# A change to a kernel

A Trainium2 kernel in raw Bass. Each change is traced through the code before it is run; then its result is given, and at the end why.

## The inputs

From the reference program:

~~~python
kernel_name = 'mk_prb_d1_jaxref_r8_f93c16'
~~~

The reference program's inputs, by name, type and shape:

~~~text
L0_attn_hidden_states: float32 [32, 256, 128]
L0_attn_Wq: float32 [128, 768]
L0_attn_Wk: float32 [128, 768]
L0_attn_Wv: float32 [128, 1536]
L0_attn_Wg: float32 [128, 1536]
L0_attn_Wo: float32 [1536, 128]
L0_attn_conv_q: float32 [768, 4]
L0_attn_conv_k: float32 [768, 4]
L0_attn_conv_v: float32 [1536, 4]
L0_attn_Wgk: float32 [128, 12]
L0_attn_Wb: float32 [128, 12]
L0_attn_b_b: float32 [12]
L0_attn_A_log: float32 [12]
L0_attn_dt_bias: float32 [12]
L0_attn_g_norm_weight: float32 [128]
L0_ffn_w_gate: float32 [352, 128]
L0_ffn_w_up: float32 [352, 128]
L0_ffn_w_down: float32 [128, 352]
~~~

## The kernel

This version passes the check below. Parts that the changes do not touch are left out, as marked.

~~~python
import concourse.bass as bass
from concourse import mybir
from contextlib import ExitStack
F32 = mybir.dt.float32
BF16 = mybir.dt.bfloat16
U32 = mybir.dt.uint32
ALU = mybir.AluOpType
ACT = mybir.ActivationFunctionType
AX = mybir.AxisListType
P = 128
NH = 12
DK = 64
NP = NH // 2
TAPS = 4
I = 352
QB = 16
BLK = 32
NBL = P // BLK
NG = 3
GH = NH // NG
GU = 8
PIECES = 4
KEEP = ((("ZBr", 0, 1), ("XQ0", 0, 1)), (("ZB", 0, 1), ("QK", 2, 1)), (("ZBr", 0, 1), ("QKt", 2, 1)), (("QK", 2, 1), ("FU", 0, 1)), (("GPr", 0, 0), ("OG", 0, 0)), (("GPr", 1, 0), ("OG", 1, 0)), (("GPr", 2, 0), ("OG", 2, 0)), (("GPr", 3, 0), ("OG", 3, 0)), (("GPr", 4, 0), ("OG", 4, 0)), (("GPr", 5, 0), ("OG", 5, 0)))
WEIGHTS_FROM, WEIGHTS_TO = ("ZBr", 0), ("QKt", 2)
ORDER = (
    ("VT", 2, 0), ("LN", 0, 1), ("LN2", 0, 1), ("VT", 5, 0), ("VTr", 2, 0), ("XN", 0, 1), ("XNr", 0, 1),
    ("QK", 0, 1), ("ZB", 0, 1), ("ZBr", 0, 1), ("QK", 1, 1), ("QKr", 0, 1), ("ZBe", 0, 1), ("QK", 2, 1),
    ("QKt", 0, 1), ("QKr", 1, 1), ("ZBg", 0, 1), ("LANEP", 3, 0), ("DDg", 0, 1), ("STORE", 0, 0), ("QKs", 0, 1),
    ("QK", 3, 1), ("VT", 4, 0), ("QKr", 2, 1), ("VP", 0, 1), ("QKt", 1, 1), ("QKs", 1, 1), ("QKt", 2, 1),
    ("QKr", 3, 1), ("VTr", 5, 0), ("VTr", 4, 0), ("DD", 0, 1), ("FETCH", 0, 0), ("VPr", 0, 1), ("QKs", 2, 1),
    ("QT", 0, 1), ("QTr", 0, 1), ("QKt", 3, 1), ("MT", 0, 0), ("QN", 0, 1), ("QT", 1, 1), ("QTr", 1, 1),
    ("MT", 1, 0), ("QT", 2, 1), ("DDg", 1, 1), ("DD", 1, 1), ("QTr", 2, 1), ("QKs", 3, 1), ("DDr", 0, 1),
    ("GC", 0, 1), ("MY", 0, 0), ("DDg", 2, 1), ("MYr", 0, 0), ("XQ0", 0, 1), ("QN", 1, 1), ("VP", 1, 1),
    ("GCr", 0, 1), ("QK", 4, 1), ("MZ", 0, 0), ("DDr", 1, 1), ("DD", 2, 1), ("QKr", 4, 1), ("MZr", 0, 0),
    ("DDg", 3, 1), ("DDr", 2, 1), ("MY2", 0, 0), ("MY", 1, 0), ("QKt", 4, 1), ("QT", 3, 1), ("VP", 2, 1),
    ("MYr", 1, 0), ("VPr", 1, 1), ("MY2r", 0, 0), ("VPr", 2, 1), ("QTr", 3, 1), ("MZ", 1, 0), ("MT", 2, 0),
    ("SSr", 0, 1), ("MY", 2, 0), ("MZr", 1, 0), ("DD", 3, 1), ("MYr", 2, 0), ("DDr", 3, 1), ("QN", 2, 1),
    ("MX", 1, 0), ("MZ2r", 0, 0), ("CJ", 0, 1), ("QK", 5, 1), ("SE", 3, 0), ("VPt", 1, 1), ("MY2r", 1, 0),
    ("QKs", 4, 1), ("MZ", 2, 0), ("GR", 0, 1), ("VPt", 2, 1), ("VPt", 0, 1), ("GRr", 0, 1), ("GRr", 1, 1),
    ("QKr", 5, 1), ("DDg", 4, 1), ("SE", 4, 0), ("MZr", 2, 0), ("GR", 1, 1), ("QKt", 5, 1), ("XQ0", 1, 1),
    ("QT", 4, 1), ("SE", 5, 0), ("SO", 5, 0), ("QKs", 5, 1), ("DD", 4, 1), ("QTr", 4, 1), ("GRr", 2, 1),
    ("MX", 2, 0), ("QT", 5, 1), ("QTr", 5, 1), ("QN", 3, 1), ("MY2r", 2, 0), ("MZ2r", 1, 0), ("SO", 6, 0),
    ("SSr", 1, 1), ("QN", 4, 1), ("GRr", 3, 1), ("SE", 6, 0), ("GR", 2, 1), ("GR", 3, 1), ("CJ", 1, 1),
    ("QN", 5, 1), ("DDr", 4, 1), ("SO", 7, 0), ("GRr", 4, 1), ("DDg", 5, 1), ("SE", 7, 0), ("SSr", 2, 1),
    ("DD", 5, 1), ("GRr", 5, 1), ("DDr", 5, 1), ("XQ", 0, 1), ("GRr", 6, 1), ("GRr", 7, 1), ("SO", 8, 0),
    ("XQr", 0, 1), ("CJ", 2, 1), ("SE", 8, 0), ("GR", 4, 1), ("GRr", 8, 1), ("SQ", 8, 0), ("VPs", 0, 1),
    ("GR", 5, 1), ("GRr", 9, 1), ("GRr", 10, 1), ("SQ", 9, 0), ("MZ2", 2, 0), ("GRr", 11, 1), ("SE", 9, 0),
    ("LOUT", 0, 1), ("SO", 9, 0), ("XR", 0, 0), ("SQ", 10, 0), ("FU", 0, 1), ("SE", 10, 0), ("SO", 10, 0),
    ("FU", 1, 1), ("LLOAD", 0, 1), ("FUr", 0, 1), ("MZ2r", 2, 0), ("FUm", 0, 1), ("FUr", 1, 1), ("SQ", 11, 0),
    ("FUm", 1, 1), ("VPs", 1, 1), ("OS", 0, 0), ("SO", 11, 0), ("SE", 11, 0), ("GP", 0, 0), ("SQ", 12, 0),
    ("SE", 12, 0), ("HQ", 0, 1), ("SO", 12, 0), ("GPr", 0, 0), ("HQ", 1, 1), ("LANEP", 0, 1), ("SE", 13, 0),
    ("SO", 13, 0), ("SQ", 13, 0), ("SQ", 14, 0), ("VT", 0, 1), ("SE", 14, 0), ("SO", 14, 0), ("OG", 0, 0),
    ("GP", 1, 0), ("SQ", 15, 0), ("OS", 1, 0), ("SE", 15, 0), ("SO", 15, 0), ("HQ", 2, 1), ("GPr", 1, 0),
    ("VP", 3, 1), ("LANEP", 1, 1), ("SE", 16, 0), ("VPr", 3, 1), ("SO", 16, 0), ("OT", 0, 0), ("GP", 2, 0),
    ("OG", 1, 0), ("SQ", 16, 0), ("SQ", 17, 0), ("VPs", 2, 1), ("SE", 17, 0), ("VT", 1, 1), ("VPr", 4, 1),
    ("OTr", 0, 0), ("VP", 4, 1), ("VTr", 0, 1), ("VPt", 3, 1), ("SO", 17, 0), ("VPs", 3, 1), ("OT", 1, 0),
    ("VPt", 4, 1), ("SO", 18, 0), ("SE", 18, 0), ("VP", 5, 1), ("GP", 3, 0), ("SQ", 18, 0), ("GPr", 2, 0),
    ("VTr", 1, 1), ("YO", 0, 0), ("OG", 2, 0), ("OTr", 1, 0), ("OS", 2, 0), ("GPr", 3, 0), ("WO", 0, 0),
    ("OT", 2, 0), ("OG", 3, 0), ("WO", 1, 0), ("OSQ", 0, 0), ("GP", 4, 0), ("GP", 5, 0), ("KT", 0, 1),
    ("OTr", 2, 0), ("GPr", 4, 0), ("VPr", 5, 1), ("VPs", 4, 1), ("OG", 4, 0), ("KTr", 0, 1), ("OT", 3, 0),
    ("OTr", 3, 0), ("GPr", 5, 0), ("OT", 4, 0), ("WO", 2, 0), ("OG", 5, 0), ("WO", 3, 0), ("OTr", 4, 0),
    ("OT", 5, 0), ("WO", 4, 0), ("OTr", 5, 0), ("VPt", 5, 1), ("WO", 5, 0), ("VT", 3, 1), ("YOr", 0, 0),
    ("HQ", 3, 1), ("HT", 0, 1), ("LANEP", 2, 1), ("HTr", 0, 1), ("VPs", 5, 1), ("HT", 1, 1), ("HTr", 1, 1),
    ("KT", 1, 1), ("VTr", 3, 1), ("KTr", 1, 1),
)
def steps_of_an_iteration():
    return list(ORDER)
RING = ("MY", "MZ", "MY2", "MX", "MZ2", "XN", "ZB", "GC", "DD", "QK", "QT", "GR", "KT", "VP", "VT", "GP", "XQ", "FU", "HT", "OT", "YO")
TAKES = {"FU": 2, "MX": 2, "GR": 2}
NRING = 6
READER = {"QK": "QKt", "VP": "VPt", "GP": "OG", ("FU", 1): "FUm"}
def reader_of(kind, a, j):
    if kind == "GR":
        return "GRr", 2 * a + j
    if kind == "MX":
        return ("MY2r", a) if j == 0 else ("MZ2r", a - 1)
    return READER.get((kind, j), READER.get(kind, kind + "r")), a
# ... lines 78 to 80 left out
    for kind, a, off in steps:
        free += frees.pop((kind, a), [])
        if kind not in RING:
# ... lines 84 to 93 left out
def build(nc, x, Wq, Wk, Wv, Wg, Wo, conv_q, conv_k, conv_v, Wgk, Wb, b_b, A_log, dt_bias, gnorm,
          w_gate, w_up, w_down, out, NB):
    T = x.shape[1]
    NT = T // P
    NU = NT * NH
    KD, VD = NH * DK, NH * P
    LANES = NBL * NU
# ... lines 101 to 105 left out
    with ctx:
        def sb(name, shape, dt=F32):
            return ctx.enter_context(nc.sbuf_tensor(name, shape, dt))
        def sem(name):
            return ctx.enter_context(nc.semaphore(name))
# ... lines 111 to 143 left out
        sp = sb("sp", [P, NT, NH])
        eb1 = sb("eb1", [P, NT, NH])
        beta = sb("beta", [P, NT, NH])
        g = sb("g", [P, NT, NH])
        eGR = sb("eGR", [P, 2, NU])
        negG2 = sb("negG2", [P, 2, NU])
        sse = sb("sse", [P, 2, NT, NH])
        rinv = sb("rinv", [P, NU])
        cj = sb("cj", [P, NU])
        sqk = sb("sqk", [P, NU])
        bq2 = sb("bq2", [P, 2, NU])
        kr = sb("kr", [P, NH])
# ... lines 156 to 160 left out
        eG2 = sb("eG2", [P, 2, NU])
        UP = sb("UP", [P, 2, NU, 2, P])
        Kt = sb("Kt", [P, NH, DK])
        V = sb("V", [P, NT, NH, P])
        laneA = sb("laneA", [P, BLK, BLK])
        laneT = sb("laneT", [P, 256])
        Ys = sb("Ys", [P, GU, BLK])
        N64 = sb("N64", [P, 2, GU, 2, BLK])
        Y2s = sb("Y2s", [P, GU, DK])
        eps0 = sb("eps0", [P, 5, P])
        eps1 = sb("eps1", [P, 2, P])
# ... lines 172 to 179 left out
        NQ = NT * I
# ... lines 181 to 189 left out
        R = [ctx.enter_context(nc.psum_tensor(f"ring{b}", [P, 512], F32)) for b in range(NRING)]
        BE = ctx.enter_context(nc.psum_tensor("bank_e", [P, 512], F32))
        BO = ctx.enter_context(nc.psum_tensor("bank_o", [P, 512], F32))
# ... lines 193 to 219 left out
        s_lout = sem("lanes_written")
        s_solved = sem("lanes_solved")
        s_xc = sem("inverses_fetched")
        s_xcd = sem("inverses_turned")
        s_be = sem("e_products")
        s_er = sem("e_read")
        s_bo = sem("o_products")
# ... lines 227 to 241 left out
        def cnt(i, per, n):
            return i * per + n
        def hold(eng):
            eng.sem_inc(s_held, 1)
        def split(eng, *sems):
            if len(set(id(s) for s in sems)) < len(sems):
                hold(eng)
        def zero(i):
            return isinstance(i, int) and i == 0
        def full(kind, a, j=0):
            return ring_full[ring[kind, a, j][0]]
        def read(kind, a, j=0):
            return ring_read[ring[kind, a, j][0]]
        def rv(i, kind, a, j=0):
            b, off, alone, n = ring[kind, a, j]
            it = i - off
            if isinstance(it, int) and it == -1:
                return alone + 1
            if isinstance(it, int) and it == NB - 1:
                n = alone
            return it * ring_uses[2][b] + (ring_uses[1][b] + n + 1)
        def bank(kind, a, j=0):
            return R[ring[kind, a, j][0]]
        def y2(a):
            return ("MX", a, 0) if a else ("MY2", 0, 0)
        def z2(a):
            return ("MX", a + 1, 1) if a < NG - 1 else ("MZ2", a, 0)
        def of(it):
            for kind, a, off in steps:
                if isinstance(it, int) and not 0 <= it + off < NB:
                    continue
                side[0] = (parity[0] + off) % 2
                yield kind, a, it + off
        parity, side = [0], [0]
        def run(eng, iteration):
            for it in (-1, 0):
                parity[0] = it % 2
                iteration(it)
            with eng.Fori(1, NB - 2, 2) as it:
                for n in range(2):
                    parity[0] = (1 + n) % 2
                    iteration(it + n)
            parity[0] = (NB - 1) % 2
            iteration(NB - 1)
        def kq():
            return KQ2[:, par(), :, :, :]
        def par():
            return side[0]
        def tri(u):
            return UP[:, par(), u, 0, :]
        def att(u):
            return UP[:, par(), u, 1, :]
        def corner(a):
            return N64[:, (par() + a) % 2, :, :, :]
        def decay(a):
            return gm[:, (2 * par() + a) % 4, :, :, :]
        def bc(ap, axis, n):
            v = ap.unsqueeze(axis)
            shape = list(v.shape)
            shape[axis] = n
            return v.broadcast_to(shape)
        def krows(h):
            return slice(DK * (h % 2), DK * (h % 2) + DK)
        def stage(k, lag):
            h = k - lag
            return h if 0 <= h < NH else None
        VT_DVE = (1,)
        E_SLOTS = list(range(3, NH + 7))
        O_SLOTS = list(range(5, NH + 7))
        x_v = x.rearrange("b (t p) d -> b p t d", p=P)
        out_v = out.rearrange("b (t p) d -> b p t d", p=P)
        to_lanes, from_lanes = (
            nc.dram_tensor(way, [NBL, NU, BLK, BLK], F32, kind="Internal").ap()
            for way in ("to_lanes", "from_lanes"))
        def units(a):
            return slice(GU * a, GU * (a + 1))
        wraw = UP[:, 1, 0:3, :, :].rearrange("p u k n -> p (u k) n")
        block = ctx.enter_context(nc.Block())
        @block.sync
        def _(sp):
# ... lines 322 to 343 left out
            def iteration(it):
                for kind, a, i in of(it):
# ... lines 346 to 356 left out
                    if kind == "LOUT":
                        sp.wait_ge(read("GR", NP - 1, 1), rv(i, "GR", NP - 1, 1))
                        if not zero(i):
                            hold(sp)
                            sp.wait_ge(s_lin, i * 16)
                        for q in range(NBL):
                            r = slice(BLK * q, BLK * q + BLK)
                            sp.dma_start(to_lanes[q].rearrange("u j i -> j u i"), UP[r, par(), :, 0, r]).then_inc(s_diag, 16)
                    if kind == "LLOAD":
                        sp.wait_ge(s_diag, cnt(i, 1, 1) * 16 * NBL)
                        if not zero(i):
                            hold(sp)
                            sp.wait_ge(s_lout, i * 16)
                        sp.dma_start(laneA[0:LANES, :, :].rearrange("l j i -> l (j i)"),
                                     to_lanes.rearrange("q u j i -> (q u) (j i)")).then_inc(s_lin, 16)
                    if kind == "STORE":
                        sp.wait_ge(s_solved, cnt(i, 1, 1))
                        if not zero(i):
                            hold(sp)
                            sp.wait_ge(s_xc, i * 16 * NBL)
                        sp.dma_start(from_lanes.rearrange("q u j i -> (q u) (j i)"),
                                     laneA[0:LANES, :, :].rearrange("l j i -> l (j i)")).then_inc(s_lout, 16)
                    if kind == "FETCH":
                        sp.wait_ge(s_lout, cnt(i, 1, 1) * 16)
                        for q in range(NBL):
                            r = slice(BLK * q, BLK * q + BLK)
                            sp.dma_start(UP[r, par(), :, 0, r], from_lanes[q].rearrange("u j i -> j u i")).then_inc(s_xc, 16)
            run(sp, iteration)
            sp.wait_ge(s_out, 16 * NB)
        @block.gpsimd
        def _(pool):
            nc.gpsimd.memset(wraw, 0.0).then_inc(s_setp, 1)
            nc.gpsimd.memset(ident[:, :], 0.0)
            nc.gpsimd.memset(ones[:, :], 1.0)
            nc.gpsimd.memset(negm[:, :, :], -30000.0)
            nc.gpsimd.memset(mhalf[:, :], -0.5)
            nc.gpsimd.memset(phalf[:, :], 0.5)
            nc.gpsimd.memset(N64[:, :, :, :, :], 0.0)
            nc.gpsimd.memset(Sb[:, :, :], 0.0).then_inc(s_setp, 1)
            pool.wait_ge(s_setp, 2)
            nc.gpsimd.affine_select(out=ident[:, :], in_=ident[:, :], compare_op=ALU.not_equal, fill=1.0,
                                    base=0, pattern=[[-1, P]], channel_multiplier=1)
# ... lines 399 to 402 left out
            nc.gpsimd.affine_select(out=negm[:, :, :], in_=negm[:, :, :], compare_op=ALU.is_gt, fill=0.0,
                                    base=0, pattern=[[0, 4], [-1, P]], channel_multiplier=1)
            nc.gpsimd.tensor_copy(identb[:, :], ones[:, :]).then_inc(s_ids, 1)
            pool.wait_ge(s_ids, 1)
            nc.gpsimd.tensor_copy(identb[:, :], ident[:, :]).then_inc(s_setp, 1)
            chain = [0, 0, 0]
            def iteration(it):
# ... lines 410 to 413 left out
                def link(ins):
                    chain[1] += 1
                    ins.then_inc(s_pch, 1)
                    pool.wait_ge(s_pch, i0 * base + chain[1])
                for kind, a, i in of(it):
# ... lines 419 to 438 left out
                    if kind == "LANEP":
                        A = laneA[0:LANES, :, :]
                        if a == 0:
                            pool.wait_ge(s_lin, cnt(i, 1, 1) * 16)
                            hold(pool)
                            link(nc.gpsimd.memset(A.rearrange("l j i -> l (j i)")[:, 0:BLK * BLK:BLK + 1], 1.0))
# ... lines 445 to 451 left out
                            link(nc.gpsimd.tensor_tensor(w, w, t, ALU.add))
                        if a == PIECES - 1:
                            pool.sem_inc(s_solved, 1)
                    if kind == "OS":
                        pool.wait_ge(s_ov, cnt(i, 3, a + 1))
                        uq = slice(4 * a, 4 * a + 4)
                        nc.gpsimd.tensor_tensor(out=rO[:, :, uq], in0=ov[:, :, uq],
                                                in1=mhalf[:, 0:8].rearrange("p (t h) -> p t h", t=NT),
                                                op=ALU.pow).then_inc(s_ro, 1)
            def counted(it):
                iteration(it)
                if isinstance(it, int) and it == -1:
                    chain[0] = chain[1]
                if isinstance(it, int) and it == 0:
                    chain[2] = chain[1] - chain[0]
            run(pool, counted)
        @block.scalar
        def _(act):
# ... lines 470 to 472 left out
            def iteration(it):
# ... lines 474 to 477 left out
                def link(ins):
                    chain[1] += 1
                    ins.then_inc(s_ach, 1)
                    act.wait_ge(s_ach, i0 * base + chain[1])
                for kind, a, i in of(it):
# ... lines 483 to 496 left out
                    if kind == "XN":
                        nc.scalar.activation(xnT[:, par(), :], b[:, 0:T], ACT.Copy).then_inc(read("XN", 0), 1)
                    if kind == "ZBe":
                        act.wait_ge(s_z, cnt(i, 1, 1))
# ... lines 501 to 503 left out
                        link(nc.scalar.activation(ez[:, :, :], nabs[:, :, :], ACT.Exp))
                        nc.scalar.activation(lz[:, :, :], ez[:, :, :], ACT.Ln, bias=1.0).then_inc(s_ez, 1)
                    if kind == "GC":
                        nc.scalar.activation(eGR[:, :, :].rearrange("p a u -> p (a u)"), b[:, 0:2 * NU],
                                             ACT.Exp).then_inc(read("GC", 0), 1)
                    if kind == "DD":
                        nc.scalar.activation(decay(a).rearrange("p h t n -> p (h t n)"), b[:, :], ACT.Exp)\
                          .then_inc(read("DD", a), 1)
                    if kind == "QK":
                        KQ = kq()
# ... lines 514 to 517 left out
                    if kind == "QKs":
                        KQ = kq()
                        act.wait_ge(read("QK", a), rv(i, "QK", a))
                        nc.scalar.activation(KQ[:, a, :, :], KQ[:, a, :, :], ACT.Silu).then_inc(s_kq, 1)
                    if kind == "QT":
# ... lines 523 to 615 left out
            def out_squares(i, h):
                act.wait_ge(s_er, cnt(i, len(E_SLOTS), E_SLOTS.index(h + 7) + 1))
                act.wait_ge(s_or, cnt(i, len(O_SLOTS), O_SLOTS.index(h + 7) + 1))
                if h or not zero(i):
                    act.wait_ge(s_osum, cnt(i, NH, h))
                for t in range(NT):
                    ins = nc.scalar.activation(junk[:, t, :], V[:, t, h, :], ACT.Square,
                                               accum_out=ssO[:, t, h:h + 1])
                ins.then_inc(s_osum, 1)
            def counted(it):
                iteration(it)
                if isinstance(it, int) and it == -1:
                    chain[0] = chain[1]
                if isinstance(it, int) and it == 0:
                    chain[2] = chain[1] - chain[0]
            run(act, counted)
        @block.vector
        def _(dve):
            total = [0]
            def setup_link(ins):
                total[0] += 1
                ins.then_inc(s_dch, 1)
                dve.wait_ge(s_dch, total[0])
            def quantise(part, dst, src, n, link):
                nb = n // QB
                v, c = qv[:, 0:n], qc[:, 0:n]
                by = lambda ap: ap.rearrange("p (b e) -> p b e", e=QB)
                if part == 0:
                    link(nc.vector.tensor_reduce(qm[:, 0:nb], by(src), AX.X, ALU.max, apply_absolute_value=True))
                    link(nc.vector.tensor_scalar(qs[:, 0:nb], qm[:, 0:nb], 1.0 / 6.0, 1e-12, ALU.mult, ALU.max))
                    link(nc.vector.reciprocal(qr[:, 0:nb], qs[:, 0:nb]))
                    link(nc.vector.tensor_scalar(qr[:, 0:nb], qr[:, 0:nb], 1.0 - 2.0 ** -23, None, ALU.mult))
                    link(nc.vector.tensor_tensor(by(v), by(src), bc(qr[:, 0:nb], 2, QB), ALU.mult))
                if part == 1:
                    link(nc.vector.tensor_scalar(c.bitcast(U32), v.bitcast(U32), 0x7F800000, None, ALU.bitwise_and))
                    link(nc.vector.tensor_scalar(c, c, 1.0, 1.5 * 2.0 ** 22, ALU.max, ALU.mult))
                if part == 2:
                    link(nc.vector.tensor_tensor(v, v, c, ALU.add))
                    link(nc.vector.tensor_tensor(v, v, c, ALU.subtract))
                if part == 3:
                    return nc.vector.tensor_tensor(by(dst), by(v), bc(qs[:, 0:nb], 2, QB), ALU.mult)
# ... lines 657 to 661 left out
            def feed_forward_weights(link):
                for n in range(2):
                    src = wraw[:, 3 * n:3 * n + 3, :].rearrange("p c k -> p (c k)")
                    for part in range(4):
                        ins = quantise(part, src, src, 3 * P, link)
                    link(ins)
                dn = hs[:, :, :].rearrange("p t i -> p (t i)")[:, 0:I]
                for part in range(4):
                    ins = quantise(part, dn, dn, I, link)
                link(ins)
                dve.sem_inc(s_setd, 1)
            def turned_weights(link):
                dve.wait_ge(s_sett, 1)
                nc.vector.tensor_copy(wgu[:, 0, :], BO[:, 0:I])
                link(nc.vector.tensor_copy(wgu[:, 1, :], BE[:, 0:I]))
                dve.sem_inc(s_setd, 1)
                dve.wait_ge(s_sett, 2)
                nc.vector.tensor_copy(wd[:, 0:2, :], BE[:, 0:2 * P])
                link(nc.vector.tensor_copy(wd[0:I - 2 * P, 2, :], BE[0:I - 2 * P, 2 * P:3 * P]))
                dve.sem_inc(s_setd, 1)
            chain = [0, total[0], 0]
            def iteration(it):
# ... lines 684 to 687 left out
                def link(ins):
                    chain[1] += 1
                    ins.then_inc(s_dch, 1)
                    dve.wait_ge(s_dch, i0 * base + chain[1])
                def taps(acc, src, wt, last):
                    before = chain[1]
                    for s in range(1, TAPS):
                        for n in range(2):
                            if s > 1:
                                dve.wait_ge(s_dch, i0 * base + before + 2 * (s - 2) + n + 1)
                            ins = nc.vector.scalar_tensor_tensor(
                                acc[:, n, s:T], src[:, n * T:n * T + T - s], wt(n)[:, TAPS - 1 - s:TAPS - s],
                                acc[:, n, s:T], ALU.mult, ALU.add)
                            if s < TAPS - 1:
                                chain[1] += 1
                                ins.then_inc(s_dch, 1)
                    ins.then_inc(last, 1)
                for kind, a, i in of(it):
# ... lines 706 to 727 left out
                        dve.sem_inc(read("ZB", 0), 1)
# ... lines 729 to 739 left out
                    if kind == "CJ":
                        uq = slice(GH * a, GH * a + GH)
                        th = lambda ap: ap.rearrange("p (t h) -> p t h", t=NT)[:, :, uq]
                        if a == 0:
                            dve.wait_ge(read("GC", 0), rv(i, "GC", 0))
                            nc.vector.tensor_copy(eG2[:, par(), :], eGR[:, 0, :])
                            nc.vector.tensor_scalar(negG2[:, par(), :], eGR[:, 0, :], -1.0, None, ALU.mult)
                        dve.wait_ge(s_sse, cnt(i, NG, a + 1))
                        link(nc.vector.reciprocal(th(rinv[:, :]), sse[:, 0, :, uq]))
                        link(nc.vector.scalar_tensor_tensor(th(cj[:, :]), th(rinv[:, :]), -1.0, beta[:, :, uq], ALU.mult, ALU.mult))
                        nc.vector.tensor_scalar(th(bq2[:, par(), :]), sse[:, 1, :, uq], 1e-5 * DK, None, ALU.mult)
                        link(nc.vector.scalar_tensor_tensor(kr[:, uq], cj[:, uq], -1.0, eGR[:, 1, uq], ALU.mult, ALU.mult))
                    if kind == "QKt":
                        dve.wait_ge(s_tap, cnt(i, NP, a + 1))
                        taps(kq()[:, a, :, :], b, lambda n: ckq[:, n, a, :], read("QK", a))
                    if kind == "QN":
                        dve.wait_ge(read("QT", a), rv(i, "QT", a))
                        nc.vector.tensor_reduce(ssr[:, :, :, 2 * a:2 * a + 2],
                                                sq[:, a % 4, :, :].rearrange("p (w t n) d -> p w t n d", w=2, t=NT),
                                                AX.X, ALU.add).then_inc(s_sums, 1)
                    if kind == "SSr":
                        dve.wait_ge(s_sums, cnt(i, NP, 2 * a + 2))
                        nc.vector.tensor_scalar(sse[:, :, :, 4 * a:4 * a + 4], ssr[:, :, :, 4 * a:4 * a + 4],
                                                1e-6, None, ALU.add).then_inc(s_sse, 1)
                    if kind == "VPt":
                        dve.wait_ge(s_vtap, cnt(i, 6, a + 1))
                        taps(vc[:, a, :, :], b, lambda n: cvv[:, 2 * a + n, :], read("VP", a))
# ... lines 767 to 805 left out
                    if kind == "HQ":
                        hf = hs[:, :, :].rearrange("p t i -> p (t i)")
                        if a == 0:
                            dve.wait_ge(read("FU", 1, 1), rv(i, "FU", 1, 1))
                        ins = quantise(a, hf, hf, NQ, link)
                        if a == 3:
                            ins.then_inc(s_hq, 1)
                    if kind == "MT":
                        if a == 0:
                            dve.wait_ge(s_xc, cnt(i, 1, 1) * 16 * NBL)
                        if a == 2 or not zero(i):
                            dve.wait_ge(full(*y2((a - 2) % NG)), rv(i if a == 2 else i - 1, *y2((a - 2) % NG)))
                        for q in range(3):
                            r = slice(BLK * q, BLK * q + BLK)
                            ins = nc.vector.transpose(corner(a)[r, :, q % 2, :], UP[r, par(), units(a), 0, r])
                        ins.then_inc(s_xcd, 1)
                    if kind == "FUm":
                        dve.wait_ge(read("FU", a, 0), rv(i, "FU", a, 0))
                        dve.wait_ge(full("FU", a, 1), rv(i, "FU", a, 1))
                        nc.vector.tensor_tensor(hs[:, a, :], hs[:, a, :], bank("FU", a, 1)[:, 0:I], ALU.mult)\
                          .then_inc(read("FU", a, 1), 1)
                    if kind == "SO":
                        if a in O_SLOTS:
# ... lines 829 to 868 left out
                        dve.sem_inc(read("YO", 0), 1)
                        dve.sem_inc(s_yr, 1)
            def counted(it):
                iteration(it)
                if isinstance(it, int) and it == -1:
                    chain[0] = chain[1]
                if isinstance(it, int) and it == 0:
                    chain[2] = chain[1] - chain[0]
            run(dve, counted)
        @block.tensor
        def _(pe):
# ... lines 880 to 899 left out
            def iteration(it):
                def take(kind, a, j=0):
                    before = rv(i, kind, a, j) - 1
                    if not zero(before):
                        pe.wait_ge(read(kind, a, j), before)
                    return bank(kind, a, j)
                def y2_product(b, a, n):
                    return mm(b[DK:P, n * DK:(n + 1) * DK], tri(GU * a + n)[0:DK, DK:P],
                              corner(a)[0:DK, n, :, :].rearrange("p s n -> p (s n)"), start=True, stop=True)
                def z2_product(b, a, n):
                    return mm(b[0:DK, n * DK:(n + 1) * DK], Y2s[DK:P, n, :], tri(GU * a + n)[DK:P, DK:P],
                              start=True, stop=True)
                for kind, a, i in of(it):
# ... lines 913 to 959 left out
                    if kind == "GR":
                        even, odd = take("GR", a, 0), take("GR", a, 1)
                        KQ = kq()
# ... lines 963 to 1002 left out
                    if kind == "FU":
                        pe.wait_ge(read("XQ", 0), rv(i, "XQ", 0))
                        for j in range(2):
                            split(pe, read("XQ", 0), read("FU", a, j))
                            b = take("FU", a, j)
                            mm(b[:, 0:I], xqT[:, a * P:(a + 1) * P], wgu[:, j, :], start=True, stop=True)\
                                .then_inc(full("FU", a, j), 1)
                    if kind == "HT":
                        b = take("HT", a)
                        pe.wait_ge(s_hq, cnt(i, 1, 1))
                        for c in range(3):
                            m = min(P, I - c * P)
                            ins = nc.tensor.transpose(b[0:m, c * P:c * P + P], hs[:, a, c * P:c * P + m], ident[:, :])
                        ins.then_inc(full("HT", a), 1)
                    if kind == "MY":
                        b = take("MY", a)
                        pe.wait_ge(s_xcd, cnt(i, NG, a + 1))
                        hold(pe)
                        for n in range(GU):
                            u = GU * a + n
                            for q in (0, 2):
                                r, o = slice(BLK * q, BLK * q + BLK), slice(BLK * (q + 1), BLK * (q + 2))
                                ins = mm(b[o, n * BLK:(n + 1) * BLK], tri(u)[r, o], corner(a)[r, n, 0, :], start=True, stop=True)
                        ins.then_inc(full("MY", a), 1)
                    if kind == "MZ":
                        b = take("MZ", a)
                        split(pe, read("MZ", a), read("MY", a))
                        pe.wait_ge(read("MY", a), rv(i, "MY", a))
                        hold(pe)
                        for n in range(GU):
                            u = GU * a + n
                            c, r1, r3 = slice(n * BLK, (n + 1) * BLK), slice(BLK, 2 * BLK), slice(3 * BLK, 4 * BLK)
                            mm(b[0:BLK, c], Ys[r1, n, :], tri(u)[r1, r1], start=True, stop=True)
                            mm(b[2 * BLK:3 * BLK, c], Ys[r3, n, :], tri(u)[r3, r3], start=True, stop=True)
                            ins = mm(b[r1, c], tri(u)[r1, r1], Ys[r1, n, :], start=True, stop=True)
                        ins.then_inc(full("MZ", a), 1)
                    if kind == "MY2":
                        b = take("MY2", a)
                        split(pe, read("MY2", a), read("MZ", a))
                        pe.wait_ge(read("MZ", a), rv(i, "MZ", a))
                        hold(pe)
                        for n in range(GU):
                            ins = y2_product(b, a, n)
                        ins.then_inc(full("MY2", a), 1)
                    if kind == "MX":
                        y, z = take("MX", a, 0), take("MX", a, 1)
# ... lines 1049 to 1096 left out
                    if kind == "SO":
                        if a in O_SLOTS:
# ... lines 1099 to 1102 left out
                            KQ = kq()
# ... lines 1104 to 1141 left out
_INS = ["L0_attn_hidden_states", "L0_attn_Wq", "L0_attn_Wk", "L0_attn_Wv", "L0_attn_Wg", "L0_attn_Wo",
# ... lines 1143 to 1145 left out
def kernel(**inputs):
# ... lines 1147 to 1152 left out
    for name in _INS:
        a = _np.ascontiguousarray(inputs[name])
        arrays[f"in_{name}_dram"] = a
        args.append(nc.dram_tensor(f"in_{name}_dram", a.shape, _mybir.dt.from_np(a.dtype), kind="ExternalInput").ap())
    shape = inputs["L0_attn_hidden_states"].shape
    o = nc.dram_tensor("out_0_dram", shape, _mybir.dt.from_np(_np.dtype("float32")), kind="ExternalOutput").ap()
# ... lines 1159 to 1162 left out
~~~

## The check

Each version is built for the chip and then run in the instruction-level simulator with its race detector on. The run must end, and the outputs must be finite and agree with the reference within bounds. A version can fail by a data race, a semaphore race, a deadlock, NaN or inf, wrong values, a read of memory that it has not written, or a refusal by the build. The simulator fills memory that was never written with NaN and refuses most reads of bytes that still belong to an earlier tile. The race detector takes semaphore waits and drains, with what follows from them, as order. Queue order serves between TensorE's matmuls and transposes, except in the row-tile case below; on another engine it does not order a compute instruction's write after an earlier compute instruction's read, whatever the distance. It also counts as data races, when nothing orders them, two engines on one PSUM bank and 32-partition quadrant, reads included; two matmuls from different row tiles of one tiling mode into one bank and quadrant; and two Pool instructions in which different Q7 cores both read or both write the same 16 partitions, the cores being counted from each operand's start partition. A wait on an engine's compute instruction covers its earlier compute instructions. Most reads of SBUF or PSUM bytes last written under another tensor's name are refused, padding included.

## Change 1, to the kernel above

~~~diff
--- before.py
+++ after.py
@@ -20,6 +20,7 @@
 GH = NH // NG
 GU = 8
 PIECES = 4
+TURNED = 3
 KEEP = ((("ZBr", 0, 1), ("XQ0", 0, 1)), (("ZB", 0, 1), ("QK", 2, 1)), (("ZBr", 0, 1), ("QKt", 2, 1)), (("QK", 2, 1), ("FU", 0, 1)), (("GPr", 0, 0), ("OG", 0, 0)), (("GPr", 1, 0), ("OG", 1, 0)), (("GPr", 2, 0), ("OG", 2, 0)), (("GPr", 3, 0), ("OG", 3, 0)), (("GPr", 4, 0), ("OG", 4, 0)), (("GPr", 5, 0), ("OG", 5, 0)))
 WEIGHTS_FROM, WEIGHTS_TO = ("ZBr", 0), ("QKt", 2)
 ORDER = (
@@ -145,7 +146,7 @@
         eb1 = sb("eb1", [P, NT, NH])
         beta = sb("beta", [P, NT, NH])
         g = sb("g", [P, NT, NH])
-        eGR = sb("eGR", [P, 2, NU])
+        eR = sb("eR", [P, NU])
         negG2 = sb("negG2", [P, 2, NU])
         sse = sb("sse", [P, 2, NT, NH])
         rinv = sb("rinv", [P, NU])
@@ -164,8 +165,9 @@
         V = sb("V", [P, NT, NH, P])
         laneA = sb("laneA", [P, BLK, BLK])
         laneT = sb("laneT", [P, 256])
+        laneX = sb("laneX", [P, BLK, BLK])
         Ys = sb("Ys", [P, GU, BLK])
-        N64 = sb("N64", [P, 2, GU, 2, BLK])
+        N64 = sb("N64", [P, NU, 2, BLK])
         Y2s = sb("Y2s", [P, GU, DK])
         eps0 = sb("eps0", [P, 5, P])
         eps1 = sb("eps1", [P, 2, P])
@@ -220,7 +222,9 @@
         s_lout = sem("lanes_written")
         s_solved = sem("lanes_solved")
         s_xc = sem("inverses_fetched")
-        s_xcd = sem("inverses_turned")
+        s_turn = sem("lanes_turned")
+        s_tout = sem("turned_lanes_written")
+        s_xcd = sem("turned_inverses_fetched")
         s_be = sem("e_products")
         s_er = sem("e_read")
         s_bo = sem("o_products")
@@ -292,7 +296,7 @@
         def att(u):
             return UP[:, par(), u, 1, :]
         def corner(a):
-            return N64[:, (par() + a) % 2, :, :, :]
+            return N64[:, units(a), :, :]
         def decay(a):
             return gm[:, (2 * par() + a) % 4, :, :, :]
         def bc(ap, axis, n):
@@ -313,6 +317,7 @@
         to_lanes, from_lanes = (
             nc.dram_tensor(way, [NBL, NU, BLK, BLK], F32, kind="Internal").ap()
             for way in ("to_lanes", "from_lanes"))
+        turned = nc.dram_tensor("turned_lanes", [TURNED, NU, BLK, BLK], F32, kind="Internal").ap()
         def units(a):
             return slice(GU * a, GU * (a + 1))
         wraw = UP[:, 1, 0:3, :, :].rearrange("p u k n -> p (u k) n")
@@ -367,6 +372,7 @@
                         if not zero(i):
                             hold(sp)
                             sp.wait_ge(s_lout, i * 16)
+                            sp.wait_ge(s_turn, i)
                         sp.dma_start(laneA[0:LANES, :, :].rearrange("l j i -> l (j i)"),
                                      to_lanes.rearrange("q u j i -> (q u) (j i)")).then_inc(s_lin, 16)
                     if kind == "STORE":
@@ -376,6 +382,21 @@
                             sp.wait_ge(s_xc, i * 16 * NBL)
                         sp.dma_start(from_lanes.rearrange("q u j i -> (q u) (j i)"),
                                      laneA[0:LANES, :, :].rearrange("l j i -> l (j i)")).then_inc(s_lout, 16)
+                    if kind == "TSTORE":
+                        sp.wait_ge(s_turn, cnt(i, 1, 1))
+                        if not zero(i):
+                            hold(sp)
+                            sp.wait_ge(s_xcd, i * 16 * TURNED)
+                        sp.dma_start(turned.rearrange("q u j i -> (q u) (j i)"),
+                                     laneX[0:TURNED * NU, :, :].rearrange("l j i -> l (j i)")).then_inc(s_tout, 16)
+                    if kind == "TFETCH":
+                        sp.wait_ge(s_tout, cnt(i, 1, 1) * 16)
+                        if not zero(i):
+                            hold(sp)
+                            sp.wait_ge(full(*y2(NG - 1)), rv(i - 1, *y2(NG - 1)))
+                        for q in range(TURNED):
+                            r = slice(BLK * q, BLK * q + BLK)
+                            sp.dma_start(N64[r, :, q % 2, :], turned[q].rearrange("u j i -> j u i")).then_inc(s_xcd, 16)
                     if kind == "FETCH":
                         sp.wait_ge(s_lout, cnt(i, 1, 1) * 16)
                         for q in range(NBL):
@@ -391,7 +412,7 @@
             nc.gpsimd.memset(negm[:, :, :], -30000.0)
             nc.gpsimd.memset(mhalf[:, :], -0.5)
             nc.gpsimd.memset(phalf[:, :], 0.5)
-            nc.gpsimd.memset(N64[:, :, :, :, :], 0.0)
+            nc.gpsimd.memset(N64[:, :, :, :], 0.0)
             nc.gpsimd.memset(Sb[:, :, :], 0.0).then_inc(s_setp, 1)
             pool.wait_ge(s_setp, 2)
             nc.gpsimd.affine_select(out=ident[:, :], in_=ident[:, :], compare_op=ALU.not_equal, fill=1.0,
@@ -452,6 +473,11 @@
                             link(nc.gpsimd.tensor_tensor(w, w, t, ALU.add))
                         if a == PIECES - 1:
                             pool.sem_inc(s_solved, 1)
+                            if not zero(i):
+                                pool.wait_ge(s_tout, i * 16)
+                                hold(pool)
+                            nc.gpsimd.tensor_copy(laneX[0:TURNED * NU, :, :],
+                                                  laneA[0:TURNED * NU, :, :].rearrange("l j i -> l i j")).then_inc(s_turn, 1)
                     if kind == "OS":
                         pool.wait_ge(s_ov, cnt(i, 3, a + 1))
                         uq = slice(4 * a, 4 * a + 4)
@@ -504,8 +530,8 @@
                         link(nc.scalar.activation(ez[:, :, :], nabs[:, :, :], ACT.Exp))
                         nc.scalar.activation(lz[:, :, :], ez[:, :, :], ACT.Ln, bias=1.0).then_inc(s_ez, 1)
                     if kind == "GC":
-                        nc.scalar.activation(eGR[:, :, :].rearrange("p a u -> p (a u)"), b[:, 0:2 * NU],
-                                             ACT.Exp).then_inc(read("GC", 0), 1)
+                        nc.scalar.activation(eG2[:, par(), :], b[:, 0:NU], ACT.Exp)
+                        nc.scalar.activation(eR[:, :], b[:, NU:2 * NU], ACT.Exp).then_inc(read("GC", 0), 1)
                     if kind == "DD":
                         nc.scalar.activation(decay(a).rearrange("p h t n -> p (h t n)"), b[:, :], ACT.Exp)\
                           .then_inc(read("DD", a), 1)
@@ -742,13 +768,12 @@
                         th = lambda ap: ap.rearrange("p (t h) -> p t h", t=NT)[:, :, uq]
                         if a == 0:
                             dve.wait_ge(read("GC", 0), rv(i, "GC", 0))
-                            nc.vector.tensor_copy(eG2[:, par(), :], eGR[:, 0, :])
-                            nc.vector.tensor_scalar(negG2[:, par(), :], eGR[:, 0, :], -1.0, None, ALU.mult)
+                            nc.vector.tensor_scalar(negG2[:, par(), :], eG2[:, par(), :], -1.0, None, ALU.mult)
                         dve.wait_ge(s_sse, cnt(i, NG, a + 1))
                         link(nc.vector.reciprocal(th(rinv[:, :]), sse[:, 0, :, uq]))
                         link(nc.vector.scalar_tensor_tensor(th(cj[:, :]), th(rinv[:, :]), -1.0, beta[:, :, uq], ALU.mult, ALU.mult))
                         nc.vector.tensor_scalar(th(bq2[:, par(), :]), sse[:, 1, :, uq], 1e-5 * DK, None, ALU.mult)
-                        link(nc.vector.scalar_tensor_tensor(kr[:, uq], cj[:, uq], -1.0, eGR[:, 1, uq], ALU.mult, ALU.mult))
+                        link(nc.vector.scalar_tensor_tensor(kr[:, uq], cj[:, uq], -1.0, eR[:, uq], ALU.mult, ALU.mult))
                     if kind == "QKt":
                         dve.wait_ge(s_tap, cnt(i, NP, a + 1))
                         taps(kq()[:, a, :, :], b, lambda n: ckq[:, n, a, :], read("QK", a))
@@ -810,15 +835,6 @@
                         ins = quantise(a, hf, hf, NQ, link)
                         if a == 3:
                             ins.then_inc(s_hq, 1)
-                    if kind == "MT":
-                        if a == 0:
-                            dve.wait_ge(s_xc, cnt(i, 1, 1) * 16 * NBL)
-                        if a == 2 or not zero(i):
-                            dve.wait_ge(full(*y2((a - 2) % NG)), rv(i if a == 2 else i - 1, *y2((a - 2) % NG)))
-                        for q in range(3):
-                            r = slice(BLK * q, BLK * q + BLK)
-                            ins = nc.vector.transpose(corner(a)[r, :, q % 2, :], UP[r, par(), units(a), 0, r])
-                        ins.then_inc(s_xcd, 1)
                     if kind == "FUm":
                         dve.wait_ge(read("FU", a, 0), rv(i, "FU", a, 0))
                         dve.wait_ge(full("FU", a, 1), rv(i, "FU", a, 1))
@@ -1016,7 +1032,8 @@
                         ins.then_inc(full("HT", a), 1)
                     if kind == "MY":
                         b = take("MY", a)
-                        pe.wait_ge(s_xcd, cnt(i, NG, a + 1))
+                        if a == 0:
+                            pe.wait_ge(s_xcd, cnt(i, 1, 1) * 16 * TURNED)
                         hold(pe)
                         for n in range(GU):
                             u = GU * a + n
@@ -1028,6 +1045,8 @@
                         b = take("MZ", a)
                         split(pe, read("MZ", a), read("MY", a))
                         pe.wait_ge(read("MY", a), rv(i, "MY", a))
+                        if a == 0:
+                            pe.wait_ge(s_xc, cnt(i, 1, 1) * 16 * NBL)
                         hold(pe)
                         for n in range(GU):
                             u = GU * a + n
~~~

### Trace

1. The diff, hunk by hunk.
   - The constant `TURNED = 3` is added. `ORDER` is context only.
   - `eGR` [P,2,NU] becomes `eR` [P,NU].
   - `laneX` [P,32,32] is new. `N64` becomes [P,NU,2,BLK].
   - `s_xcd` is renamed, and `s_turn` and `s_tout` are new.
   - `corner(a)` indexes `N64` by `units(a)` instead of by parity.
   - A DRAM tensor `turned` [3,NU,32,32] is added.
   - SP: `LLOAD` also waits on `s_turn`. New handlers `TSTORE` (`laneX` to `turned`, `s_tout`) and `TFETCH` (`turned` to `N64`, `s_xcd`) are added.
   - Pool: the memset of `N64` changes rank. The last `LANEP` piece copies a turned `laneA` into `laneX`, with `s_turn`.
   - ACT: `GC` writes `eG2` and `eR` directly.
   - DVE: `CJ` reads `eG2` and `eR`. The `MT` handler is removed.
   - PE: `MY` waits on `s_xcd` only at a=0, for 48. `MZ` at a=0 waits on `s_xc`.

2. Sizes. `GH = NH // NG` is 4. `CJ` a=0..2 covers 12 heads, and `mhalf[:, 0:8].rearrange("p (t h) -> p t h", t=NT)` beside `uq` of width 4 gives NT=2. So NU=24, LANES=96 and TURNED*NU=72. `N64` grows from 2*8*2*32*4 = 4096 to 24*2*32*4 = 6144 bytes per partition, `laneX` adds 4096, and `eR` saves 96. Growth is 6048 bytes. Some allocations are omitted, so the total cannot be formed. Two more semaphores are added, against the 256 on the core, of which some are reserved; nothing printed comes near that.

3. GC on ACT. It writes `eG2[:, par(), :]` from `b[:, 0:NU]`, then `eR` from `b[:, NU:2 * NU]`, incrementing on the second. Does the count cover the first write? A wait on an engine's compute instruction covers its earlier compute instructions, so `dve.wait_ge(read("GC", 0), ...)` in `CJ` covers both before `negG2` is formed. Who writes `eG2` and `eR` before that read? These two activations do, under those names. The operands are PSUM in and SBUF fp32 out, legal for ACT.

4. Could GC for i=2 overwrite `eG2` parity 0 while iteration 0 still reads it? The old writer was DVE, after its own program; the new one is ACT. The readers of `eG2` lie in omitted lines, so this stays an open possibility. It needs ACT to reach trip it=1, since GC has offset 1. Whether any run gets that far depends on step 8.

5. The Pool copy. Every `link` before it ends in `pool.wait_ge(s_pch, ...)`, so the final add into `laneA` has completed. The view `laneA[0:TURNED * NU, :, :].rearrange("l j i -> l i j")` keeps partitions in dim 0 and turns each 32x32 block within its lane. Input and output both start at partition 0, so the Q7 cores stay on their own 16 partitions. For i=0 there is no wait, and `s_turn` reaches 1. The next overwrite of `laneA`, `LLOAD` i=1, waits `s_turn >= 1`, and the `LANEP` pieces that follow wait for `s_lin`. That closes the reuse of `laneA`.

6. Lane layout. Lane q*24+u holds block q of unit u. Lanes 0 to 71 are q=0,1,2, the same three blocks that the old `for q in range(3)` turned. The target `N64[r, :, q % 2, :]` matches the old `corner(a)[r, :, q % 2, :]`. Layout and values would be right if the two DMA handlers ran.

7. The removed `MT` block carried the `s_xc` wait at a=0, the waits on `full(*y2(...))`, and all increments of the old `s_xcd` (3 per iteration). The `s_xc` wait reappears in `MZ` a=0. `MY` reads `tri(u)[r, o]` off-diagonal, which `FETCH` does not write, so moving that wait loses nothing visible. The reuse wait moves to `TFETCH`. The increments of `s_xcd` move there too, 3 DMAs of 16 = 48 per iteration, agreeing with `cnt(i, 1, 1) * 16 * TURNED`.

8. Do `TSTORE` and `TFETCH` ever run? Every engine walks `for kind, a, i in of(it)`, and `of` yields from `steps`. The printed source of steps is `return list(ORDER)`. A read through `ORDER` finds ("STORE", 0, 0), ("FETCH", 0, 0), ("LOUT", 0, 1) and ("LLOAD", 0, 1). It still holds ("MT", 0, 0), ("MT", 1, 0) and ("MT", 2, 0), for which no handler remains. No entry is named "TSTORE" or "TFETCH", and the diff has no hunk in `ORDER` or in `steps_of_an_iteration`. Line 78 to 93 fragments of the ring plan are partly left out, but the visible part iterates over `steps` to place banks, and the change added nothing there.

9. Could the test match under another name? `if kind == "TSTORE"` and `if kind == "TFETCH"` are exact comparisons, and "STORE" or "FETCH" satisfies neither. So SP emits no DMA into `turned`, none into `N64`, and nothing increments `s_tout` or `s_xcd`. The only `then_inc(s_xcd, 16)` sits in `TFETCH`; the DVE one was deleted.

10. Trips by hand.
    - it=-1: only offset-1 steps run, for i=0 (`LOUT`, `LLOAD`, `LANEP` 0 to 2, GC and others). None of them waits on `s_xcd`.
    - it=0: `LANEP` 3 for i=0 runs, then the Pool copy, and `s_turn`=1. `STORE` and `FETCH` run, and `s_xc` reaches 64. `MT` passes as an empty step. PE reaches ("MY", 0, 0): `if a == 0: pe.wait_ge(s_xcd, 48)`. `s_xcd` is 0 and stays 0, so PE stops for ever.
    - Middle trips: Pool at `LANEP` 3 for i=1 waits `s_tout >= 16`, also never incremented. That is a second block at it=1, in its own right.
    - Last trip: SP ends on `sp.wait_ge(s_out, 16 * NB)`, which needs output products that PE never makes.

11. Does another fault come earlier? Up to the start of it=0 the changed accesses are GC for i=0 (ACT's writes of `eG2` and `eR`), the DVE reads of `eG2` and `eR` in `CJ` for i=0, the Pool memset of `N64`, and the `laneX` copy. For i=0 nothing earlier touched `laneX`, and `N64` has no other access before the blocked `MY`. The `eG2` question of step 4 needs GC for i=2 at it=1, whose product comes from PE, already stopped at it=0. It cannot be met first.

12. Weighing. The certain fault on every schedule is the wait for `s_xcd >= 48` with no instruction emitted that raises it; the `s_tout` wait on Pool repeats the same lack. The `eG2` overwrite is merely possible and later, and the space growth is unresolved but modest. The forecast is a hang with PE at `MY` of iteration 0, whether the build or the simulator reports it.

Verdict before the run: it deadlocks (chance of passing: 3 in 100).

### Result

The version deadlocked.

~~~text
DeadlockException: Deadlock detected!
simulate(): machine quiescent with 28 timeline(s) still parked — deadlock:
  core 0 I-1410: parked on SemWait { wait: SyncWait { sync_type: semaphore, id: 101, ant_name: Some("ring_full1"), wait_mode: sem_ge_imm, wait_value: Some(10), wait_reg: None }, receive_overhead_ns: 8 }
  core 0 I-3478: parked on SemWait { wait: SyncWait { sync_type: semaphore, id: 121, ant_name: Some("first_tap"), wait_mode: sem_ge_imm, wait_value: Some(11), wait_reg: None }, receive_overhead_ns: 7 }
[cut]
~~~

## Trying a fix

Steps 8 to 10 found it: "TSTORE" and "TFETCH" are missing from `ORDER`. The cut message shows only "ring_full1" waiting for 10 and "first_tap" for 11, likely downstream of PE. A repair must schedule both handlers; the three dead "MT" entries go.

~~~diff
--- before.py
+++ after.py
@@ -27,13 +27,13 @@
     ("VT", 2, 0), ("LN", 0, 1), ("LN2", 0, 1), ("VT", 5, 0), ("VTr", 2, 0), ("XN", 0, 1), ("XNr", 0, 1),
     ("QK", 0, 1), ("ZB", 0, 1), ("ZBr", 0, 1), ("QK", 1, 1), ("QKr", 0, 1), ("ZBe", 0, 1), ("QK", 2, 1),
-    ("QKt", 0, 1), ("QKr", 1, 1), ("ZBg", 0, 1), ("LANEP", 3, 0), ("DDg", 0, 1), ("STORE", 0, 0), ("QKs", 0, 1),
+    ("QKt", 0, 1), ("QKr", 1, 1), ("ZBg", 0, 1), ("LANEP", 3, 0), ("DDg", 0, 1), ("STORE", 0, 0), ("TSTORE", 0, 0), ("QKs", 0, 1),
     ("QK", 3, 1), ("VT", 4, 0), ("QKr", 2, 1), ("VP", 0, 1), ("QKt", 1, 1), ("QKs", 1, 1), ("QKt", 2, 1),
     ("QKr", 3, 1), ("VTr", 5, 0), ("VTr", 4, 0), ("DD", 0, 1), ("FETCH", 0, 0), ("VPr", 0, 1), ("QKs", 2, 1),
-    ("QT", 0, 1), ("QTr", 0, 1), ("QKt", 3, 1), ("MT", 0, 0), ("QN", 0, 1), ("QT", 1, 1), ("QTr", 1, 1),
-    ("MT", 1, 0), ("QT", 2, 1), ("DDg", 1, 1), ("DD", 1, 1), ("QTr", 2, 1), ("QKs", 3, 1), ("DDr", 0, 1),
+    ("QT", 0, 1), ("QTr", 0, 1), ("QKt", 3, 1), ("TFETCH", 0, 0), ("QN", 0, 1), ("QT", 1, 1), ("QTr", 1, 1),
+    ("QT", 2, 1), ("DDg", 1, 1), ("DD", 1, 1), ("QTr", 2, 1), ("QKs", 3, 1), ("DDr", 0, 1),
     ("GC", 0, 1), ("MY", 0, 0), ("DDg", 2, 1), ("MYr", 0, 0), ("XQ0", 0, 1), ("QN", 1, 1), ("VP", 1, 1),
     ("GCr", 0, 1), ("QK", 4, 1), ("MZ", 0, 0), ("DDr", 1, 1), ("DD", 2, 1), ("QKr", 4, 1), ("MZr", 0, 0),
     ("DDg", 3, 1), ("DDr", 2, 1), ("MY2", 0, 0), ("MY", 1, 0), ("QKt", 4, 1), ("QT", 3, 1), ("VP", 2, 1),
-    ("MYr", 1, 0), ("VPr", 1, 1), ("MY2r", 0, 0), ("VPr", 2, 1), ("QTr", 3, 1), ("MZ", 1, 0), ("MT", 2, 0),
+    ("MYr", 1, 0), ("VPr", 1, 1), ("MY2r", 0, 0), ("VPr", 2, 1), ("QTr", 3, 1), ("MZ", 1, 0),
     ("SSr", 0, 1), ("MY", 2, 0), ("MZr", 1, 0), ("DD", 3, 1), ("MYr", 2, 0), ("DDr", 3, 1), ("QN", 2, 1),
     ("MX", 1, 0), ("MZ2r", 0, 0), ("CJ", 0, 1), ("QK", 5, 1), ("SE", 3, 0), ("VPt", 1, 1), ("MY2r", 1, 0),
~~~

SP now emits one DMA raising `s_tout` by 16 and three raising `s_xcd` by 48 per iteration, matching the Pool and PE waits. `TFETCH` waits for the last corner reader of the previous iteration, so it closes no cycle. The new risk is a race hidden until now: the ACT write of `eG2`, whose readers are left out, or a left-out reader of `N64`. The ring chain probably orders both, so passing is likely. Chance of passing: 80 in 100.

The patched version passed the check.

The run confirms that scheduling the two handlers ends the deadlock and that no fault which the check finds was hidden behind it; the patched version was not run on a chip. The patch cures the fault and gives up no part of the change. The three "MT" entries had no printed handler left, so their removal is tidying that no run tested alone. The forecast's word on the order of `eG2` and `N64` guessed at left-out lines. Its words "whose readers are left out" are false for one reader of `eG2`, the `negG2` instruction in `CJ`, which the first diff prints.

## Why change 1 failed

The deciding rule comes from the code: `of` yields only what `steps` lists, a handler emits only for a listed name, and a wait needs an emitted increment. Before the change `("MT", 0, 0)` to `("MT", 2, 0)` stood in `ORDER`, and their DVE handler raised `s_xcd` three times an iteration, as `MY` counted. A chip would hang too (not run): the Trainium skill's page on debugging hangs names unsatisfiable semaphore waits as a cause.

The trace in hindsight. Steps 8 and 9 decided it. Step 10 is false in "SP ends on `sp.wait_ge(s_out, 16 * NB)`": SP parks no later than `LOUT` for i=1 in it=0, on `read("GR", NP - 1, 1)`, because PE has stopped. For the same reason Pool parks no later than `LANEP` 0 for i=1, on `s_lin` at 32. The `s_tout` wait for i=1 is a real missing increment but is not reached. Step 4 is also false in "The readers of `eG2` lie in omitted lines": the diff prints one, the `negG2` instruction in `CJ`, though others may be omitted. The `eG2` overwrite doubt of step 4 applies to the patched version as well, whose run passed, so the checker does not object there. The space doubt is settled: the failing version built and ran, and the patch changes no size.

To carry over. When a change moves an increment into a handler selected by a name from a schedule table, look for that name in the table and for stale names whose handler is gone, before checking counts.
